# Quantised causal attention, routed low-rank experts, second attention and experts block

A Trainium2 kernel in raw Bass, and a series of changes to it. Each change is traced through the code, then its result is given.

The kernel runs four layer-normalised stages over eight tiles of 128 tokens, and the vector engine adds each stage's result into `x`. Matmul operands are split into a high and a low part, and `three` sums three products of them in PSUM. For operands such as the normalised tokens, the tensor engine writes a bank, the scalar engine copies out the high part, and the vector engine subtracts it from the same bank for the low part. The first attention loops over eight groups of heads, with weights dequantised on Pool, and the later stages reuse the same eight banks. Every engine has its own queue, and counting semaphores such as `xt_ps`, `xthi_done`, `xt_done` and `proj_read` order the queues against each other.

## The inputs

The reference program's inputs, by name, type and shape:

~~~text
L0_attn_a_hidden_states: float32 [2, 512, 512]
L0_attn_a_q_codes: int32 [512, 4096]
L0_attn_a_q_scales: float32 [4, 4096]
L0_attn_a_k_codes: int32 [512, 1024]
L0_attn_a_k_scales: float32 [4, 1024]
L0_attn_a_v_codes: int32 [512, 1024]
L0_attn_a_v_scales: float32 [4, 1024]
L0_attn_a_o_codes: int32 [4096, 512]
L0_attn_a_o_scales: float32 [32, 512]
L0_attn_b_Wq: float32 [512, 512]
L0_attn_b_Wk: float32 [512, 128]
L0_attn_b_Wv: float32 [512, 128]
L0_attn_b_Wo: float32 [512, 512]
L0_ffn_gate_w: float32 [8, 512]
L0_ffn_lora_A: float32 [8, 64, 512]
L0_ffn_lora_B: float32 [8, 512, 64]
~~~

## The kernel

This version passes the check below. Parts that the changes do not touch are left out, as marked.

~~~python
from contextlib import ExitStack
import numpy as np
import concourse.bass as bass
from concourse import mybir
F32 = mybir.dt.float32
F16 = mybir.dt.float16
BF16 = mybir.dt.bfloat16
I32 = mybir.dt.int32
U32 = mybir.dt.uint32
ALU = mybir.AluOpType
ACT = mybir.ActivationFunctionType
AX = mybir.AxisListType.X
P = 128
B, S, D = 2, 512, 512
TOK = B * S
NT = TOK // P
ST = S // P
KT = D // P
EPS = 1e-5
A_HEADS, KV_HEADS, A_HD = 32, 8, 128
GROUP = A_HEADS // KV_HEADS
B_HEADS, B_HD = 32, 16
B_ST = 4 * B_HD
EXPERTS, RANK, TOP_K = 8, 64, 2
X_UP = 2.0 ** 10
W_UP = 2.0 ** 10
PROJ_DN = 2.0 ** -18
PROJ_DN_B = 2.0 ** -15
P_UP = 2.0 ** 15
MASKED = -1e30
S_OFF = [0, P, 3 * P, 6 * P]
TRI = 10 * P
S_BANK = [(0, 0), (1, 0), (0, P), (2, 0)]
S_ORDER = (0, 2, 1, 3)
S_PLACE = {0: 0, 2: 1, 1: 2, 3: 3}
BANK_PLACES = ((0, 2), (2, 3), (3, 4))
PT_BANK = [3, 4, 7]
O_BANK = [6, 6, 6, 0, 1, 2, 6, 0]
PROJ = [("k", 0), ("q", 0), ("q", 1), ("v", 0), ("q", 2), ("q", 3), ("k", 1), ("q", 4), ("v", 1), ("q", 5), ("q", 6),
        ("q", 7)]
PROJ_BANK = [3, 4, 6, 7, 6, 6, 6, 6, 6, 6, 6, 6]
V_AT = [PROJ.index(("v", b)) for b in range(B)]
ROT_AT = [i for i, (n, _) in enumerate(PROJ) if n != "v"]
HEAD = 4
MID = {0: 4, 1: 5, 2: 7, 3: 9, 4: 10, 5: 11}
LATE = {1: 6, 2: 8}
O_MID = {6: 1, 7: 2}
O_LATE = {5: 0}
T_OFF = {0: 0, 1: S, 3: S + 3 * P, 2: 2 * S}
LN_BANK = [(0, 1), (3, 4), (3, 4), (3, 4)]
HALF = NT // 2
GATE_BANK = [5, 7]
MT_BANK = [2, 0]
LOTS = (("lora_a", "gate", "lora_b"), ("b_q", "b_kv", "b_o"))
WEIGHTS = LOTS[0] + LOTS[1]
W_COLS = {"lora_a": KT * EXPERTS * RANK, "lora_b": KT * D, "b_q": KT * D, "b_kv": KT * 2 * KV_HEADS * B_HD,
          "b_o": KT * D, "gate": KT * EXPERTS}
QUANT = ("q", "k", "v", "o")
QUANT_COLS = {"q": P, "k": P // 4, "v": P // 4, "o": P}
def T_BANK(unit):
    return (2, 7)[unit % 2]
def build(nc, t_in, out):
    ctx = ExitStack()
    with ctx:
        def sb(name, shape, dt):
            return ctx.enter_context(nc.sbuf_tensor(name, shape, dt))
        def sem(name):
            return ctx.enter_context(nc.semaphore(name))
        bank = [ctx.enter_context(nc.psum_tensor(f"bank{i}", [P, 512], F32)) for i in range(8)]
# ... lines 70 to 105 left out
        def sa(name, shape, dt):
            return a_ctx.enter_context(nc.sbuf_tensor(name, shape, dt))
# ... lines 108 to 165 left out
        hidden = hidden_.enter_context(nc.sbuf_tensor("hidden", [P, NT, EXPERTS * RANK], F32))
        hidden_.close()
        stage = ExitStack()
        def staged(name, shape, dt):
            return stage.enter_context(nc.sbuf_tensor(name, shape, dt))
# ... lines 171 to 179 left out
        scr = {n: nc.dram_tensor(f"scales_{n}", (P * QUANT_COLS[n],), F32).ap() for n in QUANT}
# ... lines 181 to 209 left out
        N_CONST = 6
        @block.sync
        def _(sp):
# ... lines 213 to 250 left out
            with sp.Fori(0, KV_HEADS - 1) as j:
                sp.wait_ge(kv_w, 2 * j + 2)
                load_kv(j + 1)
                sp.wait_ge(q_w, 4 * j + 4)
                load_q(j + 1)
                sp.wait_ge(o_w, 4 * j + 4)
                load_o(j + 1)
            sp.wait_ge(kv_w, 2 * KV_HEADS)
            sp.wait_ge(q_w, 4 * KV_HEADS)
            for n in LOTS[0]:
# ... lines 261 to 270 left out
        def _(pool):
            pool.memset(minus_half[:], -0.5).then_inc(consts, 1)
            pool.iota(iota_e[:], pattern=[[1, EXPERTS]], base=0, channel_multiplier=0,
                      allow_small_or_imprecise_dtypes=True).then_inc(consts, 1)
            pool.wait_ge(consts, 2)
            def ln_rsqrt(c, t):
                pool.wait_ge(ln_stat, 3 * (NT * c + t) + 3)
                pool.tensor_tensor(rstd[:, t:t + 1], mv[:, t, 1:2], minus_half[:], ALU.pow).then_inc(ln_rstd, 1)
# ... lines 279 to 288 left out
            def deq_kv(j, i, n):
                pool.wait_ge(kv_code, j + 1)
                flat = lambda a: a[:, i].rearrange("p g n -> p (g n)")
                dequant(n, flat(kvcode_f), flat(kvscale), flat(wkv_hi), flat(wkv_lo)).then_inc(kv_w, 1)
            def deq_q(j, g, n):
                pool.wait_ge(q_code, j + 1)
                dequant(n, qcode_f[:, g], qscale[:, g], wq_hi[:, g], wq_lo[:, g]).then_inc(q_w, 1)
            def deq_o(j, g, n):
                pool.wait_ge(o_code, j + 1)
                dequant(n, ocode_f[:, g], oscale[:, g], wo_hi[:, g], wo_lo[:, g]).then_inc(o_w, 1)
            def rope_add(j, u, idx):
                pool.wait_ge(proj_read, 12 * j + idx + 1)
                pool.tensor_tensor(rt1[:, u % 2], rt1[:, u % 2], rt2[:, u % 2], ALU.add).then_inc(rot_ready, 1)
            def rope_lo(j, u, dst, src):
                pool.wait_ge(rothi_done, 10 * j + u + 1)
                pool.tensor_tensor(dst, rt1[:, u % 2], src, ALU.subtract).then_inc(rot_done, 1)
            rot_dst = [(k_lo[:, i], k_hi[:, i]) if n == "k" else (q_lo[:, i], q_hi[:, i])
                       for n, i in PROJ if n != "v"]
            def group(j, last):
                n0 = 10 * j + 6
                o_piece = {3: 0, 4: 1, 6: 2, 7: 3}
                for u in range(10):
                    rope_add(j, u, ROT_AT[u])
                    if u in o_piece:
                        deq_o(j, o_piece[u], n0 + o_piece[u])
                    if u == 4:
                        continue
                    if u == 5:
                        rope_lo(j, 4, *rot_dst[4])
                    rope_lo(j, u, *rot_dst[u])
                    if u >= 8 and not last:
                        deq_kv(j + 1, u - 8, n0 + u - 4)
                if not last:
                    for g in range(KT):
                        deq_q(j + 1, g, n0 + 6 + g)
# ... lines 324 to 330 left out
            def largest(lot):
                c = slice(lot * 3, lot * 3 + 3)
                pool.wait_ge(amaxw_done[lot], 3)
                pool.partition_all_reduce(pow_w[:, c], amax_w[:, c], P, bass.bass_isa.ReduceOp.max
                                          ).then_inc(redw[lot], 1)
            def w_low(n, part, parts):
                pool.wait_ge(whi_done, WEIGHTS.index(n) + 1)
                w = W_COLS[n] // parts
                c = slice(part * w, (part + 1) * w)
                pool.tensor_tensor(w_lo[n][:, c], raw[n][:, c], w_hi[n][:, c], ALU.subtract).then_inc(wlo_done, 1)
            largest(0)
            w_low("lora_a", 0, 1)
            w_low("gate", 0, 1)
            between = {2 + i: ("b_q", i, 4) for i in range(4)}
            between.update({6 + i: ("b_kv", i, 2) for i in range(2)})
            def weighted(ph):
                for t in range(NT):
                    if t % HALF == 0:
                        pool.wait_ge(wfull_done, 2 * ph + t // HALF + 1)
                    pool.wait_ge(h_done, NT * ph + t + 1)
                    if t >= 2:
                        pool.wait_ge(mt_ps, 2 * NT * ph + t - 1)
                    pool.tensor_tensor(hs[:, t % 2].rearrange("p (e r) -> p e r", e=EXPERTS),
                                       hidden[:, t].rearrange("p (e r) -> p e r", e=EXPERTS),
                                       wfull[:, t].unsqueeze(2).broadcast_to([P, EXPERTS, RANK]),
                                       ALU.mult).then_inc(hs_done, 1)
                    if ph == 0 and t in between:
                        w_low(*between[t])
            for t in range(NT):
                ln_rsqrt(1, t)
            w_low("lora_b", 0, 1)
            pool.wait_ge(wlo_done, 3)
            pool.memset(kt_b[:].rearrange("p h f n -> p (h f n)").bitcast(F32), 0.0).then_inc(zeros_done, 1)
            largest(1)
            weighted(0)
            w_low("b_o", 0, 1)
            for t in range(NT):
                ln_rsqrt(2, t)
            for t in range(NT):
                i2 = t % 2
                pool.wait_ge(bq_mul, t + 1)
                pool.tensor_tensor(rq1[:, i2], rq1[:, i2], rq2[:, i2], ALU.add).then_inc(bq_rot, 1)
                pool.wait_ge(bk_mul, t + 1)
                pool.tensor_tensor(rk1[:, i2], rk1[:, i2], rk2[:, i2], ALU.add).then_inc(bk_rot, 1)
                pool.wait_ge(bq_hi, t + 1)
                st = q_stack[:, i2].rearrange("p (h e a d) -> p h e a d", h=B_HEADS, e=2, a=2)
                rq = rq1[:, i2].rearrange("p (h d) -> p h d", d=B_HD).unsqueeze(2)
                pool.tensor_tensor(st[:, :, :, 1], rq.broadcast_to([P, B_HEADS, 2, B_HD]), st[:, :, :, 0],
                                   ALU.subtract).then_inc(bq_lo, 1)
            with pool.Fori(0, KV_HEADS) as j:
                for s in range(8):
                    for c0, c1 in BANK_PLACES:
# ... lines 383 to 389 left out
        def _(act):
            def ln_hi(c, t):
                act.wait_ge(xt_ps, NT * c + t + 1)
                act.activation(xt_hi[:, :, t * P:(t + 1) * P], bank[LN_BANK[c][t % 2]][:].rearrange("p (k n) -> p k n", k=KT),
                               ACT.Copy, scale=X_UP).then_inc(xthi_done, 1)
            def codes(j, code, code_f, loaded, count, done):
                act.wait_ge(loaded, count)
# ... lines 397 to 407 left out
            def rope_hi(j, u):
                act.wait_ge(rot_ready, 10 * j + u + 1)
                act.activation(rot_hi[u], rt1[:, u % 2], ACT.Copy).then_inc(rothi_done, 1)
            def v_high(j, b):
                act.wait_ge(proj_ps, 12 * j + V_AT[b] + 1)
                act.activation(v_hi[:, b], bank[PROJ_BANK[V_AT[b]]][:], ACT.Copy, scale=PROJ_DN).then_inc(vhi_done, 1)
            def exps(n, i2, score, ready, done):
                for i in S_ORDER:
# ... lines 416 to 428 left out
            def ctx_high(j, s):
                act.wait_ge(ctx_ps, 8 * j + s + 1)
                act.activation(ctx_hi[:, s], bank[5][:], ACT.Copy, scale=1.0 / P_UP).then_inc(ctxhi_done, 1)
            def evict(j, idx):
                if PROJ[idx][0] == "v":
                    v_high(j, PROJ[idx][1])
                else:
                    rope_hi(j, ROT_AT.index(idx))
            def group(j, last):
                for idx in range(HEAD):
                    evict(j, idx)
                codes(j, ocode, ocode_f, d_o, 32 * j + 32, o_code)
                for s in range(8):
                    if s - 1 in LATE and PROJ[LATE[s - 1]][0] == "v":
                        evict(j, LATE[s - 1])
                    if s:
                        for piece in range(3):
                            pt_high(24 * j + 3 * (s - 1), piece, pt_ps, pthi_done, 1.0, pt_hi)
                    if s - 1 in MID:
                        evict(j, MID[s - 1])
                    if s - 1 in LATE and PROJ[LATE[s - 1]][0] != "v":
                        evict(j, LATE[s - 1])
                    exps(8 * j + s, s % 2, c_score, shift_done, exp_done)
                    if s:
                        ctx_high(j, s - 1)
                    if s == 3 and not last:
                        codes(j, kvcode, kvcode_f, d_kv, 64 * (j + 1) + 64, kv_code)
                    if s == 4 and not last:
                        codes(j, qcode, qcode_f, d_q, 32 * (j + 1) + 32, q_code)
                for piece in range(3):
                    pt_high(24 * j + 21, piece, pt_ps, pthi_done, 1.0, pt_hi)
                ctx_high(j, 7)
# ... lines 461 to 471 left out
            def m_high(m, src_scale):
                act.wait_ge(mt_ps, m + 1)
                act.activation(mt_hi[:, m % 2], bank[MT_BANK[m % 2]][:], ACT.Copy, scale=src_scale).then_inc(mthi_done, 1)
            def gate_exp(ph, h):
                ts = slice(h * HALF, (h + 1) * HALF)
                act.wait_ge(dif_done, 2 * ph + h + 1)
                act.activation(ex[:, ts], dif[:, ts], ACT.Exp, scale=c_gate[:, 0:1]).then_inc(ex_done, 1)
            def experts(ph):
                c = 1 + 2 * ph
                ln_hi(c, 0)
                for t in range(NT):
                    if t + 1 < NT:
                        ln_hi(c, t + 1)
                    if t == NT - 1:
                        gate_exp(ph, 1)
                    act.wait_ge(h_ps, NT * ph + t + 1)
                    act.activation(hidden[:, t], bank[t % 2][:], ACT.Copy).then_inc(h_done, 1)
                    if t == HALF:
                        gate_exp(ph, 0)
                for t in range(NT):
                    m_high(ph * 2 * NT + t, PROJ_DN_B)
                    if ph == 0 and t < 3:
                        w_high(LOTS[1][t])
# ... lines 495 to 514 left out
            def k_out(t):
# ... lines 516 to 521 left out
                for e in range(2):
                    for f in range(2):
                        last = act.activation(
                            kt[f * h:(f + 1) * h, :, e, f, ts],
                            bank[T_BANK(5 * t + 4)][e * h:(e + 1) * h].rearrange("p (c n) -> p c n", c=4), ACT.Copy)
                last.then_inc(bt_act, 1)
            ln_hi(2, 0)
            for t in range(NT):
# ... lines 530 to 538 left out
            def b_group(j, first):
                for s in range(8):
# ... lines 541 to 544 left out
                    exps(n, s % 2, c_score_b, bshift, bexp)
            b_group(0, True)
            with act.Fori(1, KV_HEADS) as j:
                b_group(j, False)
            for piece in range(3):
                pt_high(3 * (8 * KV_HEADS - 1), piece, bpt_ps, bpthi, P_UP, ptb_hi[:, 1])
            for t in range(NT):
                m_high(NT + t, 1.0 / P_UP)
            experts(1)
        @block.tensor
        def _(pe):
            def three(out_ap, a_hi, a_lo, b_hi, b_lo, k, n, stop=True):
                pe.matmul(out_ap, a_hi, b_hi, start=(k == 0), stop=False)
                pe.matmul(out_ap, a_hi, b_lo, start=False, stop=False)
                return pe.matmul(out_ap, a_lo, b_hi, start=False, stop=(stop and k == n - 1))
            def ln_t(c, t):
                i = NT * c + t
                pe.wait_ge(xn_ready, i + 1)
                if i >= 2:
                    pe.wait_ge(xt_done, i - 1)
                for k in range(KT):
                    mm = pe.transpose(bank[LN_BANK[c][t % 2]][:, k * P:(k + 1) * P], xn[:, t % 2, k * P:(k + 1) * P], ident[:])
                mm.then_inc(xt_ps, 1)
            pe.wait_ge(d_const, 16 * N_CONST)
            for t in range(NT):
                ln_t(0, t)
            pe.wait_ge(chain, 3)
            pe.wait_ge(xt_done, ST)
            def project(j, idx):
                kind, s = PROJ[idx]
                o_ap = bank[PROJ_BANK[idx]]
                if idx == 2:
                    pe.wait_ge(proj_read, 12 * j + 1)
                if idx >= HEAD:
                    before = max(i for i in range(idx) if PROJ_BANK[i] == PROJ_BANK[idx])
                    pe.wait_ge(proj_read, 12 * j + before + 1)
                b = s if kind != "q" else s // GROUP
                cols = slice(b * S, (b + 1) * S)
                if idx == 0:
                    pe.wait_ge(kv_w, 2 * j + 1)
                if idx == V_AT[0]:
                    pe.wait_ge(kv_w, 2 * j + 2)
                if idx == 1:
                    pe.wait_ge(q_w, 4 * j + 4)
                    pe.wait_ge(xt_done, NT)
                if kind == "v":
                    for t in range(ST):
                        c0 = (b * ST + t) * P
                        for g in range(KT):
                            mm = three(o_ap[:, t * P:(t + 1) * P], xt_hi[:, g, c0:c0 + P], xt_lo[:, g, c0:c0 + P],
                                       wkv_hi[:, 1, g], wkv_lo[:, 1, g], g, KT)
                else:
                    for g in range(KT):
                        hd = slice(s % GROUP * P, (s % GROUP + 1) * P)
                        a_hi, a_lo = ((wkv_hi[:, 0, g], wkv_lo[:, 0, g]) if kind == "k" else
                                      (wq_hi[:, g, hd], wq_lo[:, g, hd]))
                        mm = three(o_ap[:], a_hi, a_lo, xt_hi[:, g, cols], xt_lo[:, g, cols], g, KT)
                mm.then_inc(proj_ps, 1)
            def scores(j, s):
                b = s // GROUP
                pe.wait_ge(rot_done, 10 * j + ROT_AT.index(PROJ.index(("q", s))) + 1)
                for i in S_ORDER:
                    bk, o = S_BANK[i]
                    w = (i + 1) * P
                    if i != 2 and s:
                        pe.wait_ge(exp_done, 4 * (8 * j + s - 1) + bk + 2)
                    o_ap = bank[bk][:, o:o + w]
# ... lines 612 to 616 left out
                    if i != 0:
                        mm.then_inc(s_ps, 1)
            def transposes(n, piece, ready, need, ps, bk, i2):
                if piece == 0:
                    pe.wait_ge(ready, need)
                for k, tiles in enumerate([(0,), (1, 3), (2,)][piece]):
                    for i in range(tiles, ST):
                        o = T_OFF[tiles] - piece * S + (i - tiles) * P
                        mm = pe.transpose(bank[bk][:, o:o + P],
                                          prob[:, i2, S_OFF[i] + tiles * P:S_OFF[i] + (tiles + 1) * P], ident[:])
                mm.then_inc(ps, 1)
            def a_transposes(j, s):
                for piece in range(3):
                    if s:
                        pe.wait_ge(pt_done, 24 * j + 3 * (s - 1) + piece + 1)
                    elif piece == 2:
                        pe.wait_ge(proj_read, 12 * j + V_AT[0] + 1)
                    transposes(s, piece, prob_done, 4 * (8 * j + s) + 4, pt_ps, PT_BANK[piece], s % 2)
            def a_pv(j, s):
                b = s // GROUP
                if s % GROUP == 0:
                    pe.wait_ge(proj_read, 12 * j + V_AT[b] + 1)
                if s:
                    pe.wait_ge(ctx_done, 8 * j + s)
                for kt in (0, 1, 3, 2):
# ... lines 642 to 649 left out
                    mm = pe.matmul(o_ap, v_lo[:, b, vs], pt_hi[:, tc], start=False, stop=(kt == 2))
                mm.then_inc(ctx_ps, 1)
            def a_out(j, t):
                b = t // ST
# ... lines 654 to 659 left out
                if O_BANK[t] in O_BANK[:t]:
                    before = max(i for i in range(t) if O_BANK[i] == O_BANK[t])
                    pe.wait_ge(o_added, NT * j + before + 1)
                ts = slice((t % ST) * P, (t % ST + 1) * P)
                for hh in range(GROUP):
                    if t == ST and hh == GROUP - 1:
                        pe.wait_ge(ctx_done, 8 * j + 8)
                    mm = three(bank[O_BANK[t]][:], ctx_hi[:, b * GROUP + hh, ts], ctx_lo[:, b * GROUP + hh, ts],
                               wo_hi[:, hh], wo_lo[:, hh], hh, GROUP)
                mm.then_inc(o_ps, 1)
            with pe.Fori(0, KV_HEADS) as j:
                for idx in range(HEAD):
# ... lines 672 to 691 left out
            def backs(m0, src, name, ready, count):
                def turn(t):
                    m = m0 + t
                    pe.wait_ge(ready, count(t))
                    if m >= 2:
                        pe.wait_ge(mt_done, m - 1)
                    bk = bank[MT_BANK[m % 2]]
                    for k in range(KT):
                        mm = pe.transpose(bk[:, k * P:(k + 1) * P], src(t)[:, k * P:(k + 1) * P], ident[:])
                    mm.then_inc(mt_ps, 1)
                wh = w_hi[name][:].rearrange("p (k n) -> p k n", k=KT)
                wl = w_lo[name][:].rearrange("p (k n) -> p k n", k=KT)
                turn(0)
                for t in range(NT):
                    m = m0 + t
                    if t + 1 < NT:
                        turn(t + 1)
                    pe.wait_ge(mt_done, m + 1)
                    if m >= 2:
                        pe.wait_ge(y_added, m - 1)
                    for k in range(KT):
                        ks = slice(k * P, (k + 1) * P)
                        mm = three(bank[6 + m % 2][:], mt_hi[:, m % 2, ks], mt_lo[:, m % 2, ks], wh[:, k], wl[:, k], k, KT)
                    mm.then_inc(y_ps, 1)
            def wide(out_ap, t, name, n):
                wh = w_hi[name][:].rearrange("p (k n) -> p k n", k=KT)
                wl = w_lo[name][:].rearrange("p (k n) -> p k n", k=KT)
                ts = slice(t * P, (t + 1) * P)
                for k in range(KT):
                    mm = three(out_ap, xt_hi[:, k, ts], xt_lo[:, k, ts], wh[:, k], wl[:, k], k, KT)
                return mm
            def experts(ph):
                c = 1 + 2 * ph
                ln_t(c, 0)
                if ph == 0:
                    pe.wait_ge(wlo_done, 2)
                for t in range(NT):
                    if t + 1 < NT:
                        ln_t(c, t + 1)
                    pe.wait_ge(xt_done, NT * c + t + 1)
                    e0 = t % HALF * EXPERTS
                    wide(bank[GATE_BANK[t // HALF]][:, e0:e0 + EXPERTS], t, "gate", EXPERTS).then_inc(g_ps, 1)
                    if t >= 2:
                        pe.wait_ge(h_done, NT * ph + t - 1)
                    wide(bank[t % 2][:], t, "lora_a", D).then_inc(h_ps, 1)
                pe.wait_ge(h_done, NT * ph + NT)
                if ph == 0:
                    pe.wait_ge(wlo_done, 3)
                backs(ph * 2 * NT, lambda t: hs[:, t % 2], "lora_b", hs_done, lambda t: NT * ph + t + 1)
            experts(0)
            def stack_t(t):
                for w in range(5):
                    bk = bank[T_BANK(5 * t + w)]
                    if w == 0:
                        pe.wait_ge(bq_lo, t + 1)
                    if w == 4:
                        pe.wait_ge(bk_lo, t + 1)
                    if w == 0 and t:
                        pe.wait_ge(bt_dve, 2 * t)
                    if w == 1 and t:
                        pe.wait_ge(bt_act, 3 * t)
                    if w == 2 or w == 3:
                        pe.wait_ge(bt_act, 3 * t + w - 1)
                    if w == 4:
                        pe.wait_ge(bt_dve, 2 * t + 1)
                    for c in range(4):
                        src = (q_stack[:, t % 2, (4 * w + c) * P:(4 * w + c + 1) * P] if w < 4 else
                               k_stack[:, t % 2, c * P:(c + 1) * P])
                        mm = pe.matmul(bk[:, c * P:(c + 1) * P], src, ident_h[:], start=True, stop=True)
                    mm.then_inc(bt_ps, 1)
            ln_t(2, 0)
            pe.wait_ge(wlo_done, 3 + 4 + 2 + 1)
            for t in range(NT):
                if t + 1 < NT:
                    ln_t(2, t + 1)
                pe.wait_ge(xt_done, NT * 2 + t + 1)
                if t >= 2:
                    pe.wait_ge(bq_mul, t - 1)
# ... lines 770 to 779 left out
            def b_scores(j, s, bk, first):
# ... lines 781 to 784 left out
                for i in [i for i in S_ORDER if S_BANK[i][0] == bk]:
# ... lines 786 to 792 left out
                    mm = pe.matmul(bank[bk][:, o + w - P:o + w], ident_b[:], mask_b[:], start=False, stop=True)
                mm.then_inc(bs_ps, 1)
            def b_transposes(n, i, i2, first):
                if i == 0 and not first:
                    pe.wait_ge(bpt, 3 * n)
                pe.wait_ge(bexp, 4 * n + S_PLACE[i] + 1)
                for kt in (0, 1, 3, 2):
# ... lines 800 to 805 left out
                    if i == 3 and kt != 1:
                        mm.then_inc(bpt_ps, 1)
            def b_pv(j, s, first):
                b = s % B
# ... lines 810 to 815 left out
                for i in range(ST):
                    o_ap = bank[5][:, i * B_HD:(i + 1) * B_HD]
                    for kt in range(i + 1):
                        tc = slice(T_OFF[kt] + (i - kt) * P, T_OFF[kt] + (i - kt + 1) * P)
                        vh, vl = bv_hi[:, b * ST + kt, vc], bv_lo[:, b * ST + kt, vc]
                        mm = three(o_ap, hi[:, tc], lo[:, tc], vh, vl, kt, i + 1)
                mm.then_inc(bctx_ps, 1)
            def b_group(j, first):
                for s in range(8):
# ... lines 825 to 844 left out
        def _(dve):
            off = 0
            dve.wait_ge(d_scale, 64)
            for i, n in enumerate(QUANT):
                w = QUANT_COLS[n]
                dve.tensor_reduce(amax_q[:, i:i + 1], scn[:, off:off + w], AX, ALU.max,
                                  apply_absolute_value=True).then_inc(amaxq_done, 1)
                off += w
            def power_of_two(value, inv, c, red, done):
                dve.wait_ge(red, 1)
                dve.tensor_scalar(value[:, c], value[:, c], 1e-30, None, ALU.max).then_inc(red, 1)
                dve.wait_ge(red, 2)
                dve.tensor_single_scalar(value[:, c].bitcast(U32), value[:, c].bitcast(U32), 0x7F800000,
                                         ALU.bitwise_and).then_inc(red, 1)
                dve.wait_ge(red, 3)
                dve.reciprocal(inv[:, c], value[:, c]).then_inc(red, 1)
                dve.wait_ge(red, 4)
                dve.tensor_scalar(inv[:, c], inv[:, c], W_UP, None, ALU.mult).then_inc(done, 1)
                dve.wait_ge(done, 1)
            def ln_stats(c, t):
                i = 3 * (NT * c + t)
                dve.bn_stats(bn[:, t], x[:, t]).then_inc(ln_stat, 1)
                dve.wait_ge(ln_stat, i + 1)
                dve.bn_aggr(mv[:, t], bn[:, t]).then_inc(ln_stat, 1)
                dve.wait_ge(ln_stat, i + 2)
                dve.tensor_scalar(mv[:, t, 1:2], mv[:, t, 1:2], EPS, None, ALU.add).then_inc(ln_stat, 1)
            def ln_norm(c, t):
                i = NT * c + t
                if i >= 2:
                    dve.wait_ge(xt_ps, i - 1)
                dve.wait_ge(ln_rstd, i + 1)
                dve.tensor_scalar(xn[:, t % 2], x[:, t], mv[:, t, 0:1], rstd[:, t:t + 1], ALU.subtract,
                                  ALU.mult).then_inc(xn_ready, 1)
            def ln_lo(c, t):
                dve.wait_ge(xthi_done, NT * c + t + 1)
                dve.scalar_tensor_tensor(out=xt_lo[:, :, t * P:(t + 1) * P],
                                         in0=bank[LN_BANK[c][t % 2]][:].rearrange("p (k n) -> p k n", k=KT), scalar=X_UP,
                                         in1=xt_hi[:, :, t * P:(t + 1) * P], op0=ALU.mult,
                                         op1=ALU.subtract).then_inc(xt_done, 1)
            power_of_two(pow_q, inv_q, slice(0, 4), redq, invq_done)
            off = 0
            for i, n in enumerate(QUANT):
                w = QUANT_COLS[n]
                dve.tensor_scalar(scn[:, off:off + w], scn[:, off:off + w], inv_q[:, i:i + 1], None,
                                  ALU.mult).then_inc(scn_done, 1)
                off += w
            dve.wait_ge(d_x[0], 16)
            for t in range(3):
                ln_stats(0, t)
            dve.wait_ge(d_const, 16 * N_CONST)
            dve.tensor_copy(ident_h[:], ident[:]).then_inc(chain, 1)
            dve.tensor_copy(ident_b[:], ident[:]).then_inc(chain, 1)
            dve.tensor_copy(mask_b[:], mask_f[:]).then_inc(chain, 1)
            ln_norm(0, 0)
# ... lines 899 to 914 left out
            dve.tensor_scalar(c_score[:, 0:1], c_score[:, 0:1], k_a, None, ALU.mult).then_inc(chain, 1)
            def rope(j, u, idx):
                dve.wait_ge(proj_ps, 12 * j + idx + 1)
                if u >= 2:
                    dve.wait_ge(rot_done, 10 * j + u - 1)
# ... lines 920 to 924 left out
            def v_low(j, b):
                dve.wait_ge(vhi_done, 2 * j + b + 1)
                dve.scalar_tensor_tensor(out=v_lo[:, b], in0=bank[PROJ_BANK[V_AT[b]]][:], scalar=PROJ_DN,
                                         in1=v_hi[:, b], op0=ALU.mult, op1=ALU.subtract).then_inc(proj_read, 1)
# ... lines 929 to 938 left out
                def shifted(c0, c1):
                    dve.wait_ge(smax_done, 4 * n + c1)
                    dve.tensor_scalar(shift[:, i2, c0:c1], smax[:, i2, c0:c1], c_score[:, 1:2], None,
                                      ALU.mult).then_inc(shift_done, 1)
                row_max(n, i2, s_ps, smax_done, shifted)
            def pt_low(base, piece, hi_done, done, scale, hi, lo):
                w = S if piece < 2 else 2 * P
                c = slice(piece * S, piece * S + w)
                dve.wait_ge(hi_done, base + piece + 1)
                dve.scalar_tensor_tensor(out=lo[:, c], in0=bank[PT_BANK[piece]][:, 0:w], scalar=scale, in1=hi[:, c],
                                         op0=ALU.mult, op1=ALU.subtract).then_inc(done, 1)
# ... lines 950 to 959 left out
            def ctx_low(j, s):
                dve.wait_ge(ctxhi_done, 8 * j + s + 1)
                dve.scalar_tensor_tensor(out=ctx_lo[:, s], in0=bank[5][:], scalar=1.0 / P_UP, in1=ctx_hi[:, s],
                                         op0=ALU.mult, op1=ALU.subtract).then_inc(ctx_done, 1)
            def o_add(j, t):
                dve.wait_ge(o_ps, NT * j + t + 1)
                dve.scalar_tensor_tensor(out=x[:, t], in0=bank[O_BANK[t]][:], scalar=c_out[:, 0:1], in1=x[:, t],
                                         op0=ALU.mult, op1=ALU.add).then_inc(o_added, 1)
            def read(j, idx):
                if PROJ[idx][0] == "v":
                    v_low(j, PROJ[idx][1])
                else:
                    rope(j, ROT_AT.index(idx), idx)
            def w_largest(n):
                i = WEIGHTS.index(n)
                dve.wait_ge(d_raw[i // 3], 48)
                dve.tensor_reduce(amax_w[:, i:i + 1], raw[n], AX, ALU.max,
                                  apply_absolute_value=True).then_inc(amaxw_done[i // 3], 1)
            def w_factors(lot):
                power_of_two(pow_w, inv_w, slice(3 * lot, 3 * lot + 3), redw[lot], invw_done[lot])
                p = {n: pow_w[:, i:i + 1] for i, n in enumerate(WEIGHTS)}
                if lot == 0:
                    dve.tensor_tensor(c_ffn[:], p["lora_a"], p["lora_b"], ALU.mult).then_inc(chain, 1)
                    dve.tensor_scalar(c_gate[:], p["gate"], 1.0 / (X_UP * W_UP), None, ALU.mult).then_inc(chain, 1)
                    dve.wait_ge(chain, 10)
                    dve.tensor_scalar(c_ffn[:], c_ffn[:], 1.0 / (32.0 * W_UP), None, ALU.mult).then_inc(chain, 1)
                    return
                k_b = float(B_HD ** -0.5) / 1024.0
                dve.tensor_tensor(c_score_b[:, 0:1], p["b_q"], p["b_kv"], ALU.mult).then_inc(chain, 1)
                dve.tensor_tensor(c_out_b[:], p["b_kv"], p["b_o"], ALU.mult).then_inc(chain, 1)
                dve.wait_ge(chain, 13)
                dve.tensor_scalar(c_out_b[:], c_out_b[:], 1.0 / (32.0 * W_UP), None, ALU.mult).then_inc(chain, 1)
                dve.tensor_scalar(c_score_b[:, 1:2], c_score_b[:, 0:1], -k_b, None, ALU.mult).then_inc(chain, 1)
                dve.wait_ge(chain, 15)
                dve.tensor_scalar(c_score_b[:, 0:1], c_score_b[:, 0:1], k_b, None, ALU.mult).then_inc(chain, 1)
            def group(j, last):
                def o_add_stats(t):
                    o_add(j, t)
                    if last:
                        dve.wait_ge(o_added, NT * j + t + 1)
                        ln_stats(1, t)
                for idx in range(HEAD):
                    read(j, idx)
                for s in range(8):
                    a_row_max(8 * j + s, s % 2)
                    if s:
                        for piece in range(3):
                            pt_low(24 * j + 3 * (s - 1), piece, pthi_done, pt_done, 1.0, pt_hi, pt_lo)
                    if s in MID:
                        read(j, MID[s])
                    if s in O_MID:
                        o_add_stats(O_MID[s])
                    normalise(j, s)
                    if s:
                        ctx_low(j, s - 1)
                    if s in LATE:
                        read(j, LATE[s])
                    if s in O_LATE:
                        o_add_stats(O_LATE[s])
                    if last and s == 3:
                        w_largest("lora_a")
                        w_largest("gate")
                    if last and s == 4:
                        w_largest("lora_b")
                for piece in range(3):
                    pt_low(24 * j + 21, piece, pthi_done, pt_done, 1.0, pt_hi, pt_lo)
                o_add_stats(3)
                ctx_low(j, 7)
                if last:
                    w_factors(0)
                for t in range(ST, NT):
                    o_add_stats(t)
            with dve.Fori(0, KV_HEADS - 1) as j:
                group(j, False)
            group(KV_HEADS - 1, True)
            steps = [0]
            def step(ins):
                ins.then_inc(gate_step, 1)
                steps[0] += 1
                dve.wait_ge(gate_step, steps[0])
            pair = [P, HALF, TOP_K]
            all_e = [P, HALF, TOP_K, EXPERTS]
            def gate_choice(ph, h):
                ts = slice(h * HALF, (h + 1) * HALF)
                tiles = range(h * HALF, (h + 1) * HALF)
                dve.wait_ge(g_ps, NT * ph + (h + 1) * HALF)
                step(dve.tensor_copy(lg[:, ts], bank[GATE_BANK[h]][:, 0:HALF * EXPERTS].rearrange(
                    "p (t e) -> p t e", t=HALF)))
                for t in tiles:
                    last = dve.max(top[:, t], lg[:, t])
                step(last)
                dve.tensor_tensor(dif[:, ts], top[:, ts, 0:TOP_K], top[:, ts, 0:1].broadcast_to(pair),
                                  ALU.subtract).then_inc(dif_done, 1)
                for t in tiles:
                    last = dve.max_index(topi[:, t], top[:, t], lg[:, t])
                step(last)
                step(dve.tensor_copy(topf[:, ts], topi[:, ts, 0:TOP_K]))
                step(dve.tensor_tensor(chosen[:, ts], iota_e[:].unsqueeze(1).unsqueeze(1).broadcast_to(all_e),
                                       topf[:, ts].unsqueeze(3).broadcast_to(all_e), ALU.is_equal))
            def gate_weights(ph, h):
                ts = slice(h * HALF, (h + 1) * HALF)
                dve.wait_ge(ex_done, 2 * ph + h + 1)
                step(dve.tensor_tensor(exs[:, ts], ex[:, ts, 0:1], ex[:, ts, 1:2], ALU.add))
                step(dve.reciprocal(exr[:, ts], exs[:, ts]))
                step(dve.tensor_tensor(wgt[:, ts], ex[:, ts], exr[:, ts].broadcast_to(pair), ALU.mult))
                step(dve.tensor_tensor(chosen[:, ts], chosen[:, ts], wgt[:, ts].unsqueeze(3).broadcast_to(all_e),
                                       ALU.mult))
                dve.tensor_tensor(wfull[:, ts], chosen[:, ts, 0], chosen[:, ts, 1], ALU.add).then_inc(wfull_done, 1)
            def m_low(m, scale):
                dve.wait_ge(mthi_done, m + 1)
                dve.scalar_tensor_tensor(out=mt_lo[:, m % 2], in0=bank[MT_BANK[m % 2]][:], scalar=scale, in1=mt_hi[:, m % 2],
                                         op0=ALU.mult, op1=ALU.subtract).then_inc(mt_done, 1)
            def y_add(m, t, factor):
                dve.wait_ge(y_ps, m + 1)
                dve.scalar_tensor_tensor(out=x[:, t], in0=bank[6 + m % 2][:], scalar=factor[:, 0:1], in1=x[:, t],
                                         op0=ALU.mult, op1=ALU.add).then_inc(y_added, 1)
            def y_adds(m0, scale, factor, after):
                m_low(m0, scale)
                for t in range(NT):
                    if t + 1 < NT:
                        m_low(m0 + t + 1, scale)
                    y_add(m0 + t, t, factor)
                    if after is not None:
                        dve.wait_ge(y_added, m0 + t + 1)
                        ln_stats(after, t)
            def experts(ph, after):
                c = 1 + 2 * ph
                ln_norm(c, 0)
                ln_norm(c, 1)
                ln_lo(c, 0)
                for t in range(NT):
                    if t + 1 < NT:
                        ln_lo(c, t + 1)
                    if t + 2 < NT:
                        ln_norm(c, t + 2)
                    if ph == 0 and 1 <= t < 4:
                        w_largest(LOTS[1][t - 1])
                    if t == HALF:
                        gate_choice(ph, 0)
                    if t == HALF + 1:
                        gate_weights(ph, 0)
                    if ph == 0 and t == HALF + 2:
                        w_factors(1)
                gate_choice(ph, 1)
                gate_weights(ph, 1)
                y_adds(ph * 2 * NT, PROJ_DN_B, c_ffn, after)
            experts(0, 2)
            H2 = B_HD // 2
            def rope_products(src, o1, o2, t):
                heads = src.shape[1] // B_HD
                cs = cos_b[:, t % ST].unsqueeze(1)
                s4 = src.rearrange("p (h a d) -> p h a d", a=2, d=H2)
                v2 = o2.rearrange("p (h a d) -> p h a d", a=2, d=H2)
                for a in range(2):
                    sn = sin_b[:, t % ST, a].unsqueeze(1)
                    dve.tensor_tensor(v2[:, :, a], s4[:, :, 1 - a], sn.broadcast_to([P, heads, H2]), ALU.mult)
                return dve.tensor_tensor(o1.rearrange("p (h d) -> p h d", d=H2), src.rearrange("p (h d) -> p h d", d=H2),
                                         cs.broadcast_to([P, 2 * heads, H2]), ALU.mult)
            def kv_low(t):
                dve.wait_ge(bk_hi, t + 1)
                st = k_stack[:, t % 2].rearrange("p (h e a d) -> p h e a d", h=KV_HEADS, e=2, a=2)
                rk = rk1[:, t % 2].rearrange("p (h d) -> p h d", d=B_HD).unsqueeze(2)
# ... lines 1122 to 1161 left out
            def b_low(n, i2):
                for piece in range(3):
                    pt_low(3 * n, piece, bpthi, bpt, P_UP, ptb_hi[:, i2], ptb_lo[:, i2])
            def b_rden(n, i2, first):
                if not first:
                    dve.wait_ge(bctx, n - 1)
                dve.wait_ge(bexp, 4 * n + 4)
                dve.reciprocal(rden[:, i2], rsum[:, i2]).then_inc(brden, 1)
# ... lines 1170 to 1213 left out
def kernel(**inputs):
# ... lines 1215 to 1219 left out
    def even_odd(w, heads):
        return w.reshape(-1, heads, A_HD // 2, 2).swapaxes(2, 3).reshape(w.shape)
    def by_group(w):
        return w.reshape(KT, P, KV_HEADS, -1).transpose(2, 1, 0, 3)
    def scales_by_group(w):
        return w.reshape(KT, KV_HEADS, -1).transpose(1, 0, 2).reshape(-1)
# ... lines 1226 to 1243 left out
    t_in = {n[3:]: nc.dram_tensor(n, v.shape, mybir.dt.from_np(v.dtype), kind="ExternalInput").ap()
            for n, v in arrays.items()}
    out = nc.dram_tensor("out", (B, S, D), F32, kind="ExternalOutput").ap()
# ... lines 1247 to 1250 left out
~~~

## The check

Each version is built for the chip and then run in the instruction-level simulator with its race detector on. The run must end, and the outputs must be finite and agree with the reference within bounds. A version can fail by a data race (a PSUM bank conflict among them), a semaphore race, a deadlock, NaN or inf, wrong values, a read of memory that it has not written, or a refusal by the build. The simulator fills memory that was never written with NaN and refuses most reads of bytes that still belong to an earlier tile.

## Change 1, to the kernel above

~~~diff
--- before.py
+++ after.py
@@ -581,12 +581,9 @@
                 b = s if kind != "q" else s // GROUP
                 cols = slice(b * S, (b + 1) * S)
                 if idx == 0:
-                    pe.wait_ge(kv_w, 2 * j + 1)
-                if idx == V_AT[0]:
                     pe.wait_ge(kv_w, 2 * j + 2)
                 if idx == 1:
                     pe.wait_ge(q_w, 4 * j + 4)
-                    pe.wait_ge(xt_done, NT)
                 if kind == "v":
                     for t in range(ST):
                         c0 = (b * ST + t) * P
@@ -723,8 +720,6 @@
             def experts(ph):
                 c = 1 + 2 * ph
                 ln_t(c, 0)
-                if ph == 0:
-                    pe.wait_ge(wlo_done, 2)
                 for t in range(NT):
                     if t + 1 < NT:
                         ln_t(c, t + 1)
@@ -735,8 +730,6 @@
                         pe.wait_ge(h_done, NT * ph + t - 1)
                     wide(bank[t % 2][:], t, "lora_a", D).then_inc(h_ps, 1)
                 pe.wait_ge(h_done, NT * ph + NT)
-                if ph == 0:
-                    pe.wait_ge(wlo_done, 3)
                 backs(ph * 2 * NT, lambda t: hs[:, t % 2], "lora_b", hs_done, lambda t: NT * ph + t + 1)
             experts(0)
             def stack_t(t):
~~~

The change makes projection 0 wait for both increments of `kv_w`, and removes the tensor engine's waits for `xt_done` at `NT` and for `wlo_done` at 2 and 3. Two things are to be checked: whether other waits put all `xt_lo` tiles before the second batch's projections, and whether they put `w_lo` of `gate`, `lora_a` and `lora_b` before the matmuls that read it.

Projections 0 to 5 are `k` 0, `v` 0 and `q` 0 to 3, all of batch 0, and read tiles 0 to 3, which `pe.wait_ge(xt_done, ST)` covers. Projection 6 opens batch 1 behind `pe.wait_ge(proj_read, 12 * j + before + 1)`, a count of 6. `proj_read` rises in the vector queue's `group`, which contains no `ln_lo`. The deleted wait held projection 1, which `read(0, 1)` awaits, for eight `ln_lo`; all eight therefore precede `group`, or the printed kernel would stall. The vector queue is a strict FIFO by the Trainium skill's PSUM page, and the sixth count is raised by a vector op behind the last `ln_lo`, so `xt_lo` is complete. `scores`, which writes banks 0 and 1 where tiles 6 and 7 were transposed, waits for `rot_done` at 2, which needs `proj_read` 2 and so follows those `ln_lo` as well.

`wide` follows `ln_t(1, 0)`, which needs `xn_ready` 9, hence `ln_rstd` 9 from `ln_rsqrt(1, 0)`. On Pool that follows `w_low` of `lora_a` and `gate`, and each core finishes its share of one instruction before the next (its GPSIMD page). `backs` needs `hs_done` from `weighted(0)`, behind `pool.wait_ge(wlo_done, 3)`.

Pool's `group` calls `deq_kv(j + 1, ...)` at `u` 8 and 9, before that group's projections are awaited. Group 0's two calls must come before Pool's `group`, which holds none for its own `j`, or the printed projection 3, which needs `kv_w` 2, would stall. So projection 0 gets both counts.

Verdict: it passes the check.

Result: the version passed the check.

## Change 2, to the kernel above

~~~diff
--- before.py
+++ after.py
@@ -878,7 +878,7 @@
             def ln_lo(c, t):
                 dve.wait_ge(xthi_done, NT * c + t + 1)
                 dve.scalar_tensor_tensor(out=xt_lo[:, :, t * P:(t + 1) * P],
-                                         in0=bank[LN_BANK[c][t % 2]][:].rearrange("p (k n) -> p k n", k=KT), scalar=X_UP,
+                                         in0=bank[3 + t % 2][:].rearrange("p (k n) -> p k n", k=KT), scalar=X_UP,
                                          in1=xt_hi[:, :, t * P:(t + 1) * P], op0=ALU.mult,
                                          op1=ALU.subtract).then_inc(xt_done, 1)
             power_of_two(pow_q, inv_q, slice(0, 4), redq, invq_done)
~~~

The change makes `ln_lo` take `in0` from `bank[3 + t % 2]` for every `c`, where it had read `bank[LN_BANK[c][t % 2]]`. Two things are to be checked: whether that bank holds, for each `c`, the transposes that `ln_t` wrote and `ln_hi` read, and whether the reads of banks 3 and 4 at `c` equal to 0 are ordered against the writes of `project`.

`ln_t` writes `bank[LN_BANK[c][t % 2]]` and `ln_hi` reads there. At `c` equal to 1, 2 and 3 the table gives (3, 4), which `3 + t % 2` also gives. At `c` equal to 0 it gives (0, 1): the transposes of tile 0 are in bank 0, while `ln_lo(0, 0)`, after `xthi_done` reaches 1, takes `in0` from bank 3. The tensor queue first writes bank 3 in projection 0, behind `pe.wait_ge(xt_done, ST)`. `xt_done` is raised by `ln_lo`, so at its first call the count is 0 and the tensor queue cannot pass `ln_t(0, 2)`, which needs 1. Bank 3 has not been written when it is read.

Ahead of projection 0 the tensor queue has taken `xt_done` at 6, in `ln_t(0, 7)`, and `kv_w` at 1. Neither covers `ln_lo(0, 6)`, the seventh, which may now read bank 3 while projection 0 writes it; the wait for eight comes with projection 1. This second fault concerns tile 6, and the read of the empty bank at tile 0 comes first.

Verdict: it reads memory that it has not written, or goes out of bounds.

Result: the version read memory that it had not written, or went out of bounds.

~~~text
RuntimeError: Attempt to read data for psum tensor bank3 (id: 4) accessed memory that's uninitialized
~~~

## Change 3, to the kernel above

~~~diff
--- before.py
+++ after.py
@@ -584,9 +584,10 @@
                     pe.wait_ge(kv_w, 2 * j + 1)
                 if idx == V_AT[0]:
                     pe.wait_ge(kv_w, 2 * j + 2)
+                if idx == PROJ.index(("k", 1)):
+                    pe.wait_ge(xt_done, NT)
                 if idx == 1:
                     pe.wait_ge(q_w, 4 * j + 4)
-                    pe.wait_ge(xt_done, NT)
                 if kind == "v":
                     for t in range(ST):
                         c0 = (b * ST + t) * P
~~~

The change moves the tensor engine's wait for `xt_done` at `NT` from projection 1 to the projection `("k", 1)`. Two things are to be checked: whether every projection issued before `("k", 1)` reads only columns of `xt_hi` and `xt_lo` that the wait at `ST` covers, and whether `scores` writes banks 0 and 1 only after `ln_hi` and `ln_lo` have read the last transposes there.

`PROJ.index(("k", 1))` is 6. Projections 0 to 5 are `k` 0, `q` 0, `q` 1, `v` 0, `q` 2 and `q` 3. With `GROUP` equal to 4 their `b` is 0, so they read columns 0 to 511, tiles 0 to 3. `pe.wait_ge(xt_done, ST)` takes four increments of `ln_lo`, each behind its tile's `xthi_done`. Columns from 512 are first read by projection 6, which now carries the wait for eight.

Tiles 6 and 7 lie in banks 0 and 1. `scores(0, 0)` waits for `rot_done` at 2, raised by `rope_lo(0, 1)`, which needs `rothi_done` 2, hence `rot_ready` 2, hence `proj_read` 2 in `rope_add`. That count comes from `read` in the vector queue's `group`, which contains no `ln_lo`. In the printed kernel projection 1, which `read(0, 1)` awaits, needed all eight `ln_lo`, so they precede `group`, and the diff leaves that queue alone. The vector queue is a strict FIFO by the Trainium skill's PSUM page, and the ops of `read(0, 0)` lie between the last `ln_lo` and that count, so those reads are over by then. `ln_hi(0, 7)` precedes `ln_lo(0, 7)` through `xthi_done` 8. Both banks have been read before `scores` writes them.

Verdict: it passes the check.

Result: the version passed the check.
